# Raw-Bass fused kernel for a batch-2, 1024-step LSTM residual followed by a modulated and demodulated linear residual

A Trainium2 kernel in raw Bass, reviewed for correctness before it was run.

## The reference

~~~python
import numpy as np
import jax
import jax.numpy as jnp
def _softmax(x, axis=-1):
    return jax.nn.softmax(x, axis=axis)
def _gelu(x):
    return jax.nn.gelu(x, approximate=True)
def _silu(x):
    return jax.nn.silu(x)
def _sigmoid(x):
    return jax.nn.sigmoid(x)
def _layernorm(x, axis=-1, eps=1e-05):
    m = jnp.mean(x, axis=axis, keepdims=True)
    v = jnp.var(x, axis=axis, keepdims=True)
    return (x - m) / jnp.sqrt(v + eps)
def _scatter_add(tgt, idx, src, axis=0):
    return tgt.at[idx].add(src)
def _segment_sum(src, seg, n):
    return jax.ops.segment_sum(src, seg, n)
kernel_name = 'mk_cond_resid_d2_seqx_r4_0dcb30'
def setup_inputs(seed: int=0):
    np.random.seed(seed)
    _w = jnp.asarray
    def _rec_inputs():
        import jax
        import jax.numpy as jnp
        _rk = jax.random.key(seed)
        x = -0.000125 + 0.9999 * jax.random.normal(jax.random.fold_in(_rk, 1), (2, 1024, 256), jnp.float32)
        _lenS = 1024 - jax.random.randint(jax.random.fold_in(_rk, 7), (2,), 0, max(1, 1024 // 4) + 1, jnp.int32)
        _lenS2 = 1024 - jax.random.randint(jax.random.fold_in(_rk, 8), (2,), 0, max(1, 1024 // 4) + 1, jnp.int32)
        cond_1024 = -0.00493535 + 1.00056 * jax.random.normal(jax.random.fold_in(_rk, 11), (2, 256), jnp.float32)
        return (x, cond_1024)
    x, cond_1024 = _rec_inputs()
    def _L0_cond_setup():
        import jax, jax.numpy as jnp
        import numpy as np
        N, T, D, H = (64, 128, 256, 256)
        def lstm_scan(x, h0, Wx, Wh, b):
            xW = jnp.einsum('ntd,dg->ntg', x, Wx) + b
            Hdim = h0.shape[1]
            c0 = jnp.zeros_like(h0)
            def step(carry, xw_t):
                prev_h, prev_c = carry
                a = xw_t + prev_h @ Wh
                i = jax.nn.sigmoid(a[:, :Hdim])
                f = jax.nn.sigmoid(a[:, Hdim:2 * Hdim])
                o = jax.nn.sigmoid(a[:, 2 * Hdim:3 * Hdim])
                g = jnp.tanh(a[:, 3 * Hdim:])
                next_c = f * prev_c + i * g
                next_h = o * jnp.tanh(next_c)
                return ((next_h, next_c), next_h)
            _, hs = jax.lax.scan(step, (h0, c0), jnp.swapaxes(xW, 0, 1))
            return jnp.swapaxes(hs, 0, 1)
        key = jax.random.key(seed)
        k1, k2, k3, k4 = jax.random.split(key, 4)
        x = jax.random.normal(k1, (N, T, D), dtype=jnp.float32)
        h0 = jax.random.normal(k2, (N, H), dtype=jnp.float32)
        Wx = jax.random.normal(k3, (D, 4 * H), dtype=jnp.float32) / np.sqrt(D)
        Wh = jax.random.normal(k4, (H, 4 * H), dtype=jnp.float32) / np.sqrt(H)
        b = jnp.zeros((4 * H,), dtype=jnp.float32)
        return {'x': x, 'h0': h0, 'Wx': Wx, 'Wh': Wh, 'b': b}
    _L0_cond_all = _L0_cond_setup()
    _L0_cond_in = {k: v for k, v in _L0_cond_all.items() if k in ('Wx', 'Wh', 'b')}
    del _L0_cond_all
    def _L1_cond_setup():
        import jax, jax.numpy as jnp
        import numpy as np
        IN_FEATURES = 256
        OUT_FEATURES = 256
        BATCH = 32
        SEQ = 256
        EPS = 1e-08
        key = jax.random.key(seed)
        k1, k2, k3 = jax.random.split(key, 3)
        Efou = jax.random.normal(k1, (BATCH, SEQ, IN_FEATURES), dtype=jnp.float32)
        y = jax.random.normal(k2, (BATCH, IN_FEATURES), dtype=jnp.float32)
        weight = jax.random.normal(k3, (IN_FEATURES, OUT_FEATURES), dtype=jnp.float32)
        return {'Efou': Efou, 'y': y, 'weight': weight}
    _L1_cond_all = _L1_cond_setup()
    _L1_cond_in = {k: v for k, v in _L1_cond_all.items() if k in ('weight',)}
    del _L1_cond_all
    return {'x': x, 'cond_1024': cond_1024, 'L0_cond_Wx': _L0_cond_in['Wx'], 'L0_cond_Wh': _L0_cond_in['Wh'], 'L0_cond_b': _L0_cond_in['b'], 'L1_cond_weight': _L1_cond_in['weight']}
def reference(x, cond_1024, L0_cond_Wx, L0_cond_Wh, L0_cond_b, L1_cond_weight):
    import jax
    import jax.numpy as jnp
    def _L0_cond_ref(x, h0, Wx, Wh, b):
        import jax, jax.numpy as jnp
        import numpy as np
        N, T, D, H = (64, 128, 256, 256)
        def lstm_scan(x, h0, Wx, Wh, b):
            xW = jnp.einsum('ntd,dg->ntg', x, Wx) + b
            Hdim = h0.shape[1]
            c0 = jnp.zeros_like(h0)
            def step(carry, xw_t):
                prev_h, prev_c = carry
                a = xw_t + prev_h @ Wh
                i = jax.nn.sigmoid(a[:, :Hdim])
                f = jax.nn.sigmoid(a[:, Hdim:2 * Hdim])
                o = jax.nn.sigmoid(a[:, 2 * Hdim:3 * Hdim])
                g = jnp.tanh(a[:, 3 * Hdim:])
                next_c = f * prev_c + i * g
                next_h = o * jnp.tanh(next_c)
                return ((next_h, next_c), next_h)
            _, hs = jax.lax.scan(step, (h0, c0), jnp.swapaxes(xW, 0, 1))
            return jnp.swapaxes(hs, 0, 1)
        return lstm_scan(x, h0, Wx, Wh, b)
    def _L1_cond_ref(Efou, y, weight):
        import jax, jax.numpy as jnp
        import numpy as np
        IN_FEATURES = 256
        OUT_FEATURES = 256
        BATCH = 32
        SEQ = 256
        EPS = 1e-08
        scale = 1.0 / np.sqrt(np.float32(weight.shape[0]))
        ys = y * scale
        d = jax.lax.rsqrt(jnp.einsum('bi,io->bo', ys * ys, weight * weight) + EPS)
        out = jnp.einsum('bsi,io->bso', Efou * ys[:, None, :], weight) * d[:, None, :]
        return out
    x = x + _L0_cond_ref(x, cond_1024, L0_cond_Wx, L0_cond_Wh, L0_cond_b)
    x = x + _L1_cond_ref(x, cond_1024, L1_cond_weight)
    return x
_drawn_inputs = setup_inputs
def setup_inputs(seed=0):
    import zlib
    import numpy as np
    out = dict(_drawn_inputs(seed))
    spreads = {'L0_cond_b': (0.0, 0.1)}
    factors = {}
    for name, (base, spread) in spreads.items():
        noise = np.random.default_rng([zlib.crc32(name.encode()), seed]).standard_normal(out[name].shape)
        drawn = base * np.exp(spread * noise) if base else spread * noise
        out[name] = jnp.asarray(drawn.astype(out[name].dtype))
    for name, factor in factors.items():
        out[name] = (out[name] * factor).astype(out[name].dtype)
    return out
~~~

## The kernel

A first version; none has passed the check yet.

The kernel transposes x once into a feature-major buffer. It then runs the 1024 LSTM steps in device loops of 64 steps, with two PSUM sets so that bias and input projections for the next 32 steps are written in the idle slots of the current 32. The g-gate weights and bias are doubled so one Sigmoid serves f, i and g. The cell keeps c/2, and a four-element scan updates both batch rows at once. Hidden states are collected by GpSimd, added to x, and multiplied by per-batch modulated weights, with the residual added through an identity matmul.

~~~python
import concourse.bass as bass
from concourse import mybir
from contextlib import ExitStack
P = 128
F32 = mybir.dt.float32
ACT = mybir.ActivationFunctionType
ALU = mybir.AluOpType
def build(nc, x, cond, Wx, Wh, b, w, out):
    B, SEQ, D = x.shape
    K = D // P
    G = 4
    I_, F_, O_, G_ = range(G)
    T = 32
    SETS = 2
    BODY = SETS * T
    NBLK = SEQ // T
    COLS = T * B
    AG = (F_, I_, G_)
    NA = len(AG)
    TT = SEQ // P
    ctx = ExitStack()
    with ctx:
        def sb(name, shape):
            return ctx.enter_context(nc.sbuf_tensor(name, shape, F32))
        def sem(name):
            return ctx.enter_context(nc.semaphore(name))
        wx_sb = sb("wx_sb", [P, K, G * D])
        wh_sb = sb("wh_sb", [P, K, G * D])
        bias_sb = sb("bias_sb", [P, G * D])
        ones = sb("ones", [P, P])
        ident = sb("ident", [P, P])
        xrow = sb("xrow", [P, B, TT, D])
        xT = sb("xT", [P, K, SEQ + T, B])
        xblk = sb("xblk", [P, SETS, K, T, B])
        hblk = sb("hblk", [P, SETS, T, K, B])
        hist = sb("hist", [P, SEQ, K, B])
        gates = sb("gates", [P, K, NA, B, 2])
        ogate = sb("ogate", [P, K, B])
        cell = sb("cell", [P, K, 2, 8])
        tanhc = sb("tanhc", [P, K, B])
        condT = sb("condT", [P, K, B])
        ysq = sb("ysq", [P, K, B])
        yscale = sb("yscale", [P, K, B])
        w_sb = sb("w_sb", [P, K, D])
        wsq = sb("wsq", [P, K, D])
        dm = sb("dm", [P, B, D])
        wmod = sb("wmod", [P, B, K, D])
        ores = sb("ores", [P, B, TT, D])
        pA = [[ctx.enter_context(nc.psum_tensor(f"pA{s}{j}", [P, T, NA, B], F32)) for j in range(K)] for s in range(SETS)]
        pO = [ctx.enter_context(nc.psum_tensor(f"pO{s}", [P, T, K, B], F32)) for s in range(SETS)]
        pX = [ctx.enter_context(nc.psum_tensor(f"pX{s}", [P, 512], F32)) for s in range(2)]
        s_wx, s_wh, s_b, s_x, s_c, s_w, s_out = (sem(n) for n in ("s_wx", "s_wh", "s_b", "s_x", "s_c", "s_w", "s_out"))
        s_ms, s_id, s_xT, s_xTc, s_scale, s_setup = (sem(n) for n in ("s_ms", "s_id", "s_xT", "s_xTc", "s_scale", "s_setup"))
        s_xb, s_fill, s_hcopied = (sem(n) for n in ("s_xb", "s_fill", "s_hcopied"))
        s_a = [sem(f"s_a{j}") for j in range(K)]
        s_o = sem("s_o")
        s_sa = [sem(f"s_sa{j}") for j in range(K)]
        s_so = sem("s_so")
        s_u = [sem(f"s_u{j}") for j in range(K)]
        s_cell = [sem(f"s_cell{j}") for j in range(K)]
        s_th = [sem(f"s_th{j}") for j in range(K)]
        s_h = [sem(f"s_h{j}") for j in range(K)]
        s_ysq, s_dmp, s_sqrt, s_dm, s_wm, s_xn, s_y, s_yc = (sem(n) for n in ("s_ysq", "s_dmp", "s_sqrt", "s_dm", "s_wm", "s_xn", "s_y", "s_yc"))
        s_yd = sem("s_yd")
        s_yr = sem("s_yr")
        block = ctx.enter_context(nc.Block())
        NX = B * TT
        NXT = NX * K
        def prev(blk, ls):
            st, t = divmod(ls - 1, T)
            return hblk[:, st % SETS, t, :, :]
        @block.sync
        def _(sp):
            for n in range(NX):
                bb, tt = n // TT, n % TT
                sp.dma_start(xrow[:, bb, tt, :], x[bb, tt * P:(tt + 1) * P, :]).then_inc(s_x, 16)
                if n == 0:
                    sp.dma_start(wx_sb[:, :, :], Wx.rearrange("(k p) g -> p k g", p=P)).then_inc(s_wx, 16)
                    sp.dma_start(wh_sb[:, :, :], Wh.rearrange("(k p) g -> p k g", p=P)).then_inc(s_wh, 16)
            for n in range(NX):
                bb, tt = n // TT, n % TT
                sp.wait_ge(s_yc, n + 1)
                sp.dma_start(out[bb, tt * P:(tt + 1) * P, :], ores[:, bb, tt, :]).then_inc(s_out, 16)
            sp.wait_ge(s_out, 16 * NX)
        @block.gpsimd
        def _(pool):
            pool.memset(ident[:, :], 0.0).then_inc(s_ms, 1)
            pool.wait_ge(s_ms, 1)
            pool.affine_select(out=ident[:, :], in_=ident[:, :], compare_op=ALU.not_equal, fill=1.0,
                               base=0, pattern=[[-1, P]], channel_multiplier=1).then_inc(s_id, 1)
            pool.memset(xT[:, :, SEQ:SEQ + T, :], 0.0).then_inc(s_xb, 1)
            pool.wait_ge(s_xTc, NXT)
            pool.tensor_copy(xblk[:, 0, :, :, :], xT[:, :, 0:T, :]).then_inc(s_xb, 1)
            with pool.Fori(0, NBLK // SETS) as it:
                i = it * SETS
                for st in range(SETS):
                    if st == 0:
                        pool.wait_ge(s_fill, i)
                    else:
                        pool.wait_ge(s_fill, i + 1)
                    pool.tensor_copy(xblk[:, 1 - st, :, :, :], xT[:, :, bass.ds((i + (st + 1)) * T, T), :]).then_inc(s_xb, 1)
                    for j in range(K):
                        pool.wait_ge(s_h[j], (i + (st + 1)) * T + 1)
                    pool.tensor_copy(hist[:, bass.ds((i + st) * T, T), :, :], hblk[:, st, :, :, :]).then_inc(s_hcopied, 1)
        @block.scalar
        def _(act):
            for bb in range(B):
                act.dma_start(condT[:, :, bb], cond[bb, :].rearrange("(k p) -> p k", p=P),
                              allow_slow_non_contiguous=True).then_inc(s_c, 16)
            act.wait_ge(s_setup, 1)
            act.dma_start(bias_sb[0:1, :], b.rearrange("(a n) -> a n", a=1)).then_inc(s_b, 16)
            act.dma_start(w_sb[:, :, :], w.rearrange("(k p) o -> p k o", p=P)).then_inc(s_w, 16)
            act.wait_ge(s_dmp, 1)
            act.activation(dm[:, :, :], pX[0][:, :].rearrange("p (b d) -> p b d", b=B), ACT.Sqrt).then_inc(s_sqrt, 1)
            with act.Fori(0, SEQ, BODY) as i:
                for ls in range(BODY):
                    st, t = divmod(ls, T)
                    for j in range(K):
                        act.wait_ge(s_a[j], i + (ls + 1))
                        act.activation(gates[:, j, :, :, 1], pA[st][j][:, t, :, :], ACT.Sigmoid).then_inc(s_sa[j], 1)
                    act.wait_ge(s_cell[0], i + (ls + 1))
                    act.activation(tanhc[:, 0, :], cell[:, 0, 1 - ls % 2, 2:6:2], ACT.Tanh, scale=2.0).then_inc(s_th[0], 1)
                    act.wait_ge(s_o, i + (ls + 1))
                    act.activation(ogate[:, :, :], pO[st][:, t, :, :], ACT.Sigmoid).then_inc(s_so, 1)
                    act.wait_ge(s_cell[1], i + (ls + 1))
                    act.activation(tanhc[:, 1, :], cell[:, 1, 1 - ls % 2, 2:6:2], ACT.Tanh, scale=2.0).then_inc(s_th[1], 1)
            for n in range(NX):
                act.wait_ge(s_y, n + 1)
                act.activation(ores[:, n // TT, n % TT, :], pX[n % 2][:, 0:D], ACT.Copy).then_inc(s_yc, 1)
        @block.tensor
        def _(pe):
            pe.wait_ge(s_id, 1)
            for n in range(NX):
                pe.wait_ge(s_x, 16 * (n + 1))
                bb, tt = n // TT, n % TT
                for k in range(K):
                    m = n * K + k
                    if m >= 2:
                        pe.wait_ge(s_xTc, m - 1)
                    pe.transpose(pX[m % 2][:, 0:P], xrow[:, bb, tt, k * P:(k + 1) * P], ident[:, :]).then_inc(s_xT, 1)
            pe.wait_ge(s_ysq, 1)
            pe.wait_ge(s_xTc, NXT)
            for bb in range(B):
                for k in range(K):
                    last = pe.matmul(pX[0][:, bb * D:(bb + 1) * D], ysq[:, k, bb:bb + 1].broadcast_to([P, P]), wsq[:, k, :],
                                     start=(k == 0), stop=(k == K - 1))
            last.then_inc(s_dmp, 1)
            def chunk(q, j):
                return slice(q * D + j * P, q * D + (j + 1) * P)
            def dest(st, q, j, lo, hi):
                if q == O_:
                    return pO[st][:, lo:hi, j, :]
                return pA[st][j][:, lo:hi, AG.index(q), :]
            def fillers(st):
                first = {}
                todo = []
                for j in range(K):
                    for q in (F_, I_, G_, O_):
                        bank = "o" if q == O_ else j
                        todo.append((q, j, None, bank not in first))
                        first[bank] = True
                        for k in range(K):
                            todo.append((q, j, k, False))
                out = []
                for q, j, k, start in todo:
                    def one(q=q, j=j, k=k, start=start):
                        d = dest(st, q, j, 0, T)
                        if k is None:
                            return pe.matmul(d, bias_sb[:, chunk(q, j)], ones[:, 0:COLS], start=start, stop=False,
                                             skip_group_check=True)
                        return pe.matmul(d, wx_sb[:, k, chunk(q, j)], xblk[:, st, k, :, :], start=False, stop=False,
                                         skip_group_check=True)
                    out.append(one)
                return out
            def rec(st, t, q, j, k, h):
                return pe.matmul(dest(st, q, j, t, t + 1), wh_sb[:, k, chunk(q, j)], h[:, k, :], start=False, stop=True,
                                 skip_group_check=True)
            pe.wait_ge(s_scale, 3)
            pe.wait_ge(s_xb, 2)
            for f in fillers(0):
                last = f()
            last.then_inc(s_fill, 1)
            with pe.Fori(0, SEQ, BODY) as i:
                for ls in range(BODY):
                    st, t = divmod(ls, T)
                    h = prev(0, ls)
                    if t == 0:
                        todo = fillers(1 - st)
                    pe.wait_ge(s_h[0], i + (ls + 1))
                    for j in range(K):
                        for q in AG:
                            rec(st, t, q, j, 0, h)
                    pe.wait_ge(s_h[1], i + (ls + 1))
                    for j in range(K):
                        for q in AG:
                            last = rec(st, t, q, j, 1, h)
                        last.then_inc(s_a[j], 1)
                    for k in range(K):
                        for j in range(K):
                            last = rec(st, t, O_, j, k, h)
                    last.then_inc(s_o, 1)
                    if t >= T - len(todo) - 1 and t < T - 1:
                        n = t - (T - len(todo) - 1)
                        if n == 0:
                            pe.wait_ge(s_xb, i // T + (st + 3))
                        last = todo[n]()
                        if n == len(todo) - 1:
                            last.then_inc(s_fill, 1)
            pe.wait_ge(s_wm, B * K)
            for n in range(NX):
                bb, tt = n // TT, n % TT
                pe.wait_ge(s_xn, 1)
                if n >= 2:
                    pe.wait_ge(s_yc, n - 1)
                for k in range(K):
                    xs = xT[:, k, tt * P:(tt + 1) * P, bb]
                    pe.matmul(pX[n % 2][:, 0:D], xs, wmod[:, bb, k, :], start=(k == 0), stop=False, skip_group_check=True)
                for k in range(K):
                    xs = xT[:, k, tt * P:(tt + 1) * P, bb]
                    last = pe.matmul(pX[n % 2][:, k * P:(k + 1) * P], xs, ident[:, :], start=False, stop=(k == K - 1), skip_group_check=True)
                last.then_inc(s_y, 1)
        @block.vector
        def _(dve):
            dve.memset(bias_sb[:, :], 0.0).then_inc(s_setup, 1)
            dve.memset(ones[:, :], 1.0).then_inc(s_scale, 1)
            dve.memset(gates[:, :, :, :, :], 0.0)
            dve.memset(cell[:, :, :, :], 0.0).then_inc(s_setup, 1)
            for n in range(NX):
                bb, tt = n // TT, n % TT
                for k in range(K):
                    m = n * K + k
                    dve.wait_ge(s_xT, m + 1)
                    dve.tensor_copy(xT[:, k, tt * P:(tt + 1) * P, bb], pX[m % 2][:, 0:P]).then_inc(s_xTc, 1)
            dve.wait_ge(s_c, 16 * B)
            dve.tensor_copy(hblk[:, SETS - 1, T - 1, :, :], condT[:, :, :])
            dve.tensor_scalar(yscale[:, :, :], condT[:, :, :], 1.0 / D ** 0.5, None, ALU.mult).then_inc(s_yd, 1)
            dve.wait_ge(s_yd, 1)
            dve.tensor_tensor(ysq[:, :, :], yscale[:, :, :], yscale[:, :, :], ALU.mult).then_inc(s_yd, 1)
            dve.wait_ge(s_yd, 2)
            dve.wait_ge(s_w, 16)
            dve.tensor_tensor(wsq[:, :, :], w_sb[:, :, :], w_sb[:, :, :], ALU.mult).then_inc(s_ysq, 1)
            dve.wait_ge(s_wx, 16)
            dve.wait_ge(s_wh, 16)
            dve.wait_ge(s_b, 16)
            gsl = slice(G_ * D, (G_ + 1) * D)
            dve.tensor_scalar(bias_sb[:, gsl], bias_sb[:, gsl], 2.0, None, ALU.mult)
            dve.tensor_scalar(wx_sb[:, :, gsl], wx_sb[:, :, gsl], 2.0, None, ALU.mult).then_inc(s_scale, 1)
            dve.tensor_scalar(wh_sb[:, :, gsl], wh_sb[:, :, gsl], 2.0, None, ALU.mult).then_inc(s_scale, 1)
            dve.wait_ge(s_sqrt, 1)
            dve.reciprocal(dm[:, :, :], dm[:, :, :]).then_inc(s_dm, 1)
            dve.wait_ge(s_dm, 1)
            for bb in range(B):
                for k in range(K):
                    dve.scalar_tensor_tensor(out=wmod[:, bb, k, :], in0=w_sb[:, k, :], scalar=yscale[:, k, bb:bb + 1],
                                             in1=dm[:, bb, :], op0=ALU.mult, op1=ALU.mult).then_inc(s_wm, 1)
            for j in range(K):
                dve.wait_ge(s_wm, B * K)
                dve.memset(tanhc[:, j, :], 0.0).then_inc(s_h[j], 1)
            with dve.Fori(0, SEQ, BODY) as i:
                for ls in range(BODY):
                    st, t = divmod(ls, T)
                    par = ls % 2
                    if t == 0:
                        if st == 1:
                            dve.wait_ge(s_hcopied, i // T)
                        else:
                            dve.wait_ge(s_hcopied, i // T)
                    for j in range(K):
                        dve.wait_ge(s_sa[j], i + (ls + 1))
                        dve.scalar_tensor_tensor(out=cell[:, j, par, 3:7:2], in0=gates[:, j, 2, :, 1], scalar=-0.5,
                                                 in1=gates[:, j, 1, :, 1], op0=ALU.add, op1=ALU.mult).then_inc(s_u[j], 1)
                        dve.wait_ge(s_u[j], i + (ls + 1))
                        dve.tensor_tensor_scan(cell[:, j, 1 - par, 1:5], gates[:, j, 0, :, :].rearrange("p b c -> p (b c)"),
                                               cell[:, j, par, 2:6], 0.0, ALU.mult, ALU.add).then_inc(s_cell[j], 1)
                    for j in range(K):
                        dve.wait_ge(s_th[j], i + (ls + 1))
                        if j == 0:
                            dve.wait_ge(s_so, i + (ls + 1))
                        dve.tensor_tensor(hblk[:, st, t, j, :], tanhc[:, j, :], ogate[:, j, :], ALU.mult).then_inc(s_h[j], 1)
            dve.wait_ge(s_hcopied, NBLK)
            dve.tensor_tensor(xT[:, :, 0:SEQ, :], xT[:, :, 0:SEQ, :], hist[:, :, :, :].rearrange("p t k b -> p k t b"),
                              ALU.add).then_inc(s_xn, 1)
_INS = ['x', 'cond_1024', 'L0_cond_Wx', 'L0_cond_Wh', 'L0_cond_b', 'L1_cond_weight']
_OUTS = [((2, 1024, 256), 'float32')]
def kernel(**inputs):
    import numpy as _np
    import concourse.bacc as _bacc
    from concourse import mybir as _mybir
    from concourse.bass_utils import run_bass_kernel_spmd as _run
    nc = _bacc.Bacc("TRN2", target_bir_lowering=False, num_devices=1)
    arrays, args = {}, []
    for name in _INS:
        a = _np.ascontiguousarray(inputs[name])
        arrays[f"in_{name}_dram"] = a
        args.append(nc.dram_tensor(f"in_{name}_dram", a.shape, _mybir.dt.from_np(a.dtype), kind="ExternalInput").ap())
    for i, (shape, dtype) in enumerate(_OUTS):
        dt = _mybir.dt.from_np(_np.dtype(dtype))
        args.append(nc.dram_tensor(f"out_{i}_dram", shape, dt, kind="ExternalOutput").ap())
    build(nc, *args)
    r = _run(nc, [arrays], core_ids=[0])
    got = tuple(r.results[0][f"out_{i}_dram"] for i in range(len(_OUTS)))
    return got[0]
~~~

## The check

The check is the build for the chip, then a run in the instruction-level simulator with its race detector on. The run must end, and the outputs must be finite and agree with the reference within bounds. The ways it can end:

A. it passes
B. a data race: two accesses to the same memory (SBUF, PSUM or DRAM) that nothing orders, a PSUM bank conflict among them
C. a semaphore race: a wait that different increments can meet, or an increment or clear that is not ordered with a wait and can change what the wait sees
D. deadlock or hang: instructions wait on each other for ever, whether the build finds the cycle, the simulator stops, or the run times out
E. NaN or inf turns up in an output or on the way
F. wrong values: finite, but they differ from the reference by more than the check allows
G. a read of memory that was never written or still holds another tile's data, or an access out of bounds
H. the build refuses the kernel: no space, an operand or instruction that the hardware rules do not allow, or a check of the builder such as low-precision accumulation
I. the chip stops the program with an error

## The review, before the run

**Input loads (least trusted).** SP issues sixteen x DMAs back to back, all with `.then_inc(s_x, 16)`, and PE waits at each partial sum with `pe.wait_ge(s_x, 16 * (n + 1))`. The Trainium skill's page on DMA says a partial wait on a semaphore shared by DMAs in flight can be filled by a later transfer's early engines. All these transfers have 128 partitions, equal size and one issuing queue, so an in-order queue model accepts them. A detector that treats them as unordered would report a semaphore race. `s_c` and `s_out` are waited only at their totals, and the remaining loads have their own semaphores.

**PSUM.** There are eight tensors: four `pA` of 768 B, two `pO` of 512 B and two `pX` of 2 KiB. The scheme needs one bank each, because PE writes `pA[st][1]` while ACT reads `pA[st][0]`. This rests on the allocator padding to banks.
- Given that, before PE reuses a bank it waits on `s_h[0]`. DVE raises that only after `s_sa[0]`, `s_sa[1]`, `s_th[0]` and `s_so`, so every ACT read of the step has finished.
- Fillers write set `1 - st`, last read in the previous block.
- The first filler in each bank has start=True. Later columns find clear bits and overwrite, then the wx and recurrent matmuls accumulate.
- `pX` alternates under `s_xTc`, then `s_dmp`/`s_sqrt`/`s_wm`, then `s_yc`.

**Filler counts.** `todo` has 2·4·3 = 24 entries, issued at t = 7..30. `s_xb` starts at 2 and gains one per block. PE needs `i // T + (st + 3)`, which is 34 on the last block, and the pool total is 2 + 32 = 34. `s_fill` is 1 before the loop. Pool waits for i or i+1, exactly the fill of the block that last read that `xblk` half. The last copy reads the zero tail `xT[SEQ:SEQ+T]`, which is in bounds.

**hblk and hist.** `s_h[j]` starts at 1, and pool waits for `(i + (st + 1)) * T + 1`, the end of the block. DVE waits `s_hcopied >= i // T`. For st=1 that is exactly the previous user of the half; for st=0 it is stricter than needed. Neither forms a cycle, since pool's copy needs only completed steps. `prev(0, 0)` is `hblk[:, 1, 31]`, initialised from `condT`.

**Cell scan.** data0 is 0, f0, 0, f1 and data1 is `cell[par, 2:6]` = c0, u0, c1, u1. The output at 1:5 puts the new c at indices 2 and 4, where tanh (`2:6:2`, scale 2.0) and the next step read it. u goes to 3 and 5, overwriting a stale copy. `s_u` covers u to scan; the ACT round trip through `s_cell`/`s_th` covers scan to the next step.

**Same-engine ordering.** The memsets of `gates` and `cell` and the `hblk` seed have no wait of their own. They rely on DVE completing in order, with later DVE semaphores waited (`s_yd`, `s_dm`, `s_wm`). Other DVE read-after-write pairs have explicit waits. Pool's zero tail is ordered through `s_xb`, PE and `s_fill`.

**Setup.** `bias_sb` is zeroed, then its row is loaded after `s_setup`, then scaled after `s_b`. `s_scale` reaches 3 only after wh is scaled. ACT's Sqrt needs `s_dmp`; DVE raises `s_ysq` before waiting on `s_sqrt`, so there is no cycle.

**Uninitialised reads.** The zero slots in `gates`, cell 2..5, all `hblk` columns and both halves of `pX[0]` are written first.

**Numerics.** The path is fp32. sigmoid(2g) − 0.5 is tanh(g)/2, consistent with a c/2 cell. Dropping EPS 1e-8 beside a sum near 1 is harmless. The final `hist` rearrange matches [k, t, b], and the identity matmul adds the updated x as the reference does.

**Builder rules.** Matmul operands differ in shape but not in size (`ones[:, 0:COLS]` against [T, B], `h[:, k, :]` against [1, 2]); this is acceptable if only counts are compared. SBUF use is roughly 100 KiB per partition.

Chances: A 0.55, B 0.08, C 0.17, D 0.03, E 0.01, F 0.04, G 0.02, H 0.09, I 0.01.

Forecast: A

## The result

The version failed with a semaphore race.

~~~text
SemaphoreRace: PE (I-990) waits for semaphore $103 s_x >= 16, which can be met by SP (I-52) (incremented it to 16) and also by SP (I-55) (incremented it to 32): on hardware the wait may pass after either.
~~~

## The repair

A later version passed the same check. Against the failing version:

~~~diff
--- before.py
+++ after.py
@@ -17,6 +17,7 @@
     COLS = T * B
     AG = (F_, I_, G_)
     NA = len(AG)
+    XL = 2
     TT = SEQ // P
     ctx = ExitStack()
     with ctx:
@@ -49,7 +50,8 @@
         pA = [[ctx.enter_context(nc.psum_tensor(f"pA{s}{j}", [P, T, NA, B], F32)) for j in range(K)] for s in range(SETS)]
         pO = [ctx.enter_context(nc.psum_tensor(f"pO{s}", [P, T, K, B], F32)) for s in range(SETS)]
         pX = [ctx.enter_context(nc.psum_tensor(f"pX{s}", [P, 512], F32)) for s in range(2)]
-        s_wx, s_wh, s_b, s_x, s_c, s_w, s_out = (sem(n) for n in ("s_wx", "s_wh", "s_b", "s_x", "s_c", "s_w", "s_out"))
+        s_wx, s_wh, s_b, s_c, s_w, s_out = (sem(n) for n in ("s_wx", "s_wh", "s_b", "s_c", "s_w", "s_out"))
+        s_x = [sem(f"s_x{n}") for n in range(B * XL)]
         s_ms, s_id, s_xT, s_xTc, s_scale, s_setup = (sem(n) for n in ("s_ms", "s_id", "s_xT", "s_xTc", "s_scale", "s_setup"))
         s_xb, s_fill, s_hcopied = (sem(n) for n in ("s_xb", "s_fill", "s_hcopied"))
         s_a = [sem(f"s_a{j}") for j in range(K)]
@@ -71,9 +73,10 @@
             return hblk[:, st % SETS, t, :, :]
         @block.sync
         def _(sp):
-            for n in range(NX):
-                bb, tt = n // TT, n % TT
-                sp.dma_start(xrow[:, bb, tt, :], x[bb, tt * P:(tt + 1) * P, :]).then_inc(s_x, 16)
+            for n in range(B * XL):
+                bb, lo = n // XL, n % XL * (TT // XL)
+                sp.dma_start(xrow[:, bb, lo:lo + TT // XL, :],
+                             x[bb, lo * P:(lo + TT // XL) * P, :].rearrange("(n p) d -> p n d", p=P)).then_inc(s_x[n], 16)
                 if n == 0:
                     sp.dma_start(wx_sb[:, :, :], Wx.rearrange("(k p) g -> p k g", p=P)).then_inc(s_wx, 16)
                     sp.dma_start(wh_sb[:, :, :], Wh.rearrange("(k p) g -> p k g", p=P)).then_inc(s_wh, 16)
@@ -131,7 +134,8 @@
         def _(pe):
             pe.wait_ge(s_id, 1)
             for n in range(NX):
-                pe.wait_ge(s_x, 16 * (n + 1))
+                if n % (TT // XL) == 0:
+                    pe.wait_ge(s_x[n // (TT // XL)], 16)
                 bb, tt = n // TT, n % TT
                 for k in range(K):
                     m = n * K + k
~~~

## Which parts matter

Each of these was run through the same check:

- only the part of the repair at lines 20 to 20 (from `TT = SEQ // P`) of the failing version: failed with a semaphore race, as before

## Why

**The fault.** SP issues the x loads in one loop: `sp.dma_start(xrow[:, bb, tt, :], x[bb, tt * P:(tt + 1) * P, :]).then_inc(s_x, 16)`. `NX = B * TT` is 2 · 8 = 16, so sixteen DMAs add to one semaphore and SP waits for nothing between them. PE consumes the tiles one at a time with `pe.wait_ge(s_x, 16 * (n + 1))`. Every one of those waits except the last, at 256, asks for a partial sum of a semaphore that several DMAs in flight increment.

**How the message comes about.** In code order, trip n = 0 of the SP loop issues the first x load, then the `wx_sb` and `wh_sb` loads, and trip n = 1 issues the second x load. That order fits the numbers I-52 and I-55, which lie three apart. PE's wait for 16 is the one at n = 0, and it is meant to guard `xrow[:, 0, 0, :]`. SP does not hold the second x load back until the first has landed or PE has passed its wait. The increments of either load can therefore be what lets the wait for 16 pass, which is what the tool says of I-52 and I-55.

The Trainium skill's "DMA: Bandwidth & Descriptors" gives the mechanism. One DMA runs on up to 16 SDMA engines, each adding 1 when its own share lands, and nothing orders the engines against each other. Fifteen increments from the first load and one early increment from the second also make 16. One engine's share of the first tile is then still missing when PE starts the transpose.

**What the repair does.** It replaces the shared semaphore by `s_x = [sem(f"s_x{n}") for n in range(B * XL)]`, four semaphores. SP issues one x DMA per semaphore, with `.then_inc(s_x[n], 16)`. PE waits `pe.wait_ge(s_x[n // (TT // XL)], 16)`. Each semaphore now receives 16 in all, from one DMA, and is waited on only at that total, so no other transfer can meet the wait.

The indices agree. SP's load number is bb · 2 + half. PE's n is bb · 8 + tt, so n // 4 is bb · 2 + tt // 4. The wait at `n % (TT // XL) == 0` covers the next three tiles, because they arrive in the same DMA. The rearrangement `"(n p) d -> p n d"` puts the same rows in the same places of `xrow`. This is a cure and not a silencing: the wait now means that the data has landed.

**Which lines matter.** The constant `XL = 2` alone was run and failed as before; nothing in the failing version reads it. The semaphore list, the new SP loop and the new PE wait depend on each other and were not run apart. Merging sixteen loads into four does not itself remove the race; it keeps the number of semaphores down. Two other forms should also do, both not run: sixteen semaphores with one load each, or a single PE wait for `16 * NX` before the transposes.

**What is not settled.** The tool printed only the wait for 16. The waits for 32 to 240 have the same form, but no message for them is shown. `s_c` and `s_out` are also shared by several DMAs but are waited on only at their totals; the repair leaves them alone and the later version passed. Nothing else in the kernel changed, so the other orderings were accepted as written.

## On a chip

It could do harm on a chip: PE could transpose an `xrow` tile of which some partitions have not landed, and the wrong values would enter `xT`, the recurrence and the output with no error. This rests on the Trainium skill's "DMA: Bandwidth & Descriptors", which reports stale partitions seen on trn2 when two DMAs in flight share a semaphore; this kernel was not run on a chip.

## The review in hindsight

The review named the cause but chose another letter. Its first paragraph quotes both guilty lines, states the rule about early engine completions, and then sets it aside: "All these transfers have 128 partitions, equal size and one issuing queue, so an in-order queue model accepts them." That model was assumed. Equal shape and a common queue say nothing of how far each of the sixteen engines has got, and the page cited in that same paragraph says that completion is not FIFO per issuing engine.

The code settled it before any run: no wait stands between the x loads in the SP loop, and PE's first wait on `s_x` is for 16 of an eventual 256. Case C deserved most of the chance instead of 0.17.

The remark that `s_c` and `s_out` are waited on only at their totals was right. It is the very distinction that should have decided the forecast.

## What to carry to other kernels

For each semaphore that DMAs increment, list the DMAs that can be in flight together and the values waited for. A wait for less than the value the semaphore reaches once all of those in flight have landed can be met by the wrong transfer, even when all were issued from one queue with the same shape. Give each transfer that is waited on separately its own semaphore, or wait only for the total. Look for this wherever a load is split into pieces so that a consumer can start early.
